# A change to a kernel

A Trainium2 kernel in raw Bass. Each change is traced through the code before it is run; then its result is given, and at the end why.

## The inputs

From the reference program:

~~~python
kernel_name = 'mk_xattn_ffn_d1_seqx_r8_d5d75f'
~~~

The reference program's inputs, by name, type and shape:

~~~text
x: float32 [8, 56, 128]
ctx_1024: float32 [8, 1500, 128]
L0_xattn_Wq: float32 [128, 1024]
L0_xattn_Wk: float32 [128, 1024]
L0_xattn_Wv: float32 [128, 1024]
L0_xattn_Wo: float32 [1024, 128]
L0_ffn_phi_w: float32 [2048, 128]
L0_ffn_phi_b: float32 [2048]
L0_ffn_expert_w: float32 [64, 128, 128]
L0_ffn_expert_b: float32 [64, 128]
~~~

## The kernel

This version passes the check below. Parts that the changes do not touch are left out, as marked.

~~~python
from contextlib import ExitStack
import concourse.bass as bass
from concourse import mybir
F32 = mybir.dt.float32
F32R = mybir.dt.float32r
ALU = mybir.AluOpType
ACT = mybir.ActivationFunctionType
AX = mybir.AxisListType
def xattn_softmoe_kernel(
    nc: bass.Bass,
    x: bass.AP,
    ctx_1024: bass.AP,
    Wq: bass.AP,
    Wk: bass.AP,
    Wv: bass.AP,
    Wo: bass.AP,
    phi_w: bass.AP,
    phi_b: bass.AP,
    expert_w: bass.AP,
    expert_b: bass.AP,
    out: bass.AP,
):
    B, T, D = x.shape
    M = ctx_1024.shape[1]
    INNER = Wq.shape[1]
    DH = 64
    HEADS = INNER // DH
    ROWS = HEADS * T
    NT = ROWS // 128
    NC = 12
    CK = M // NC
    KB = 3
    KW = M // KB
    CPB = NC // KB
    PAIRS = B // 2
    PT = 2 * T
    TOK = B * T
    EPS = 1e-5
    SCALE = DH ** -0.5
    N_EXP, _, H = expert_w.shape
    SLOTS = phi_w.shape[0]
    P_SLOT = SLOTS // N_EXP
    NS = SLOTS // 128
    EPT = 128 // P_SLOT
    NQ = TOK // PT
    LC = SLOTS // 512
    BW = 256
    BR = SLOTS // BW
    assert ROWS == NT * 128 and NT == 7 and M == NC * CK and KW <= 512 and D == 128
    GROUPS = ((0, 3), (3, 7))
    def wait(eng, sem, value):
        if isinstance(value, int) and value <= 0:
            return
        eng.wait_ge(sem, value)
    with ExitStack() as ctx:
        def sem(name):
            return ctx.enter_context(nc.semaphore(name))
        def sb(name, shape, dt=F32):
            return ctx.enter_context(nc.sbuf_tensor(name, shape, dt))
        scores = ctx.enter_context(nc.psum_tensor("scores", [128, KB, 512], F32))
        turned = ctx.enter_context(nc.psum_tensor("turned", [128, 2, 512], F32))
        acc = ctx.enter_context(nc.psum_tensor("acc", [128, 512], F32))
        misc = ctx.enter_context(nc.psum_tensor("misc", [128, 2, 512], F32))
# ... lines 64 to 78 left out
        def at(name, shape, dt, address):
            return nc.alloc_sbuf_tensor_at(name, shape, dt, offset=address)
        def nbytes(shape):
            n = 4
            for d in shape[1:]:
                n *= d
            return n
        def take(name, shape, dt=F32):
            address = place[0]
            place[0] += (nbytes(shape) + 31) // 32 * 32
            return at(name, shape, dt, address), address
        pT_h, pT_h_at = take("pT_h", [128, NT, NC, 128], F32R)
        pT_l, pT_l_at = take("pT_l", [128, NT, NC, 128], F32R)
        TILE = nbytes([1, NC, 128])
# ... lines 93 to 137 left out
        comb = logit
# ... lines 139 to 142 left out
        csum = [at(f"csum{q}", [PT, P_SLOT], F32, stats_at[q] + 640) for q in range(NQ)]
# ... lines 144 to 215 left out
        cmax_dve = sem("cmax_dve")
        dsub_pool = sem("dsub_pool")
        csub_dve = sem("csub_dve")
        csub_pool = sem("csub_pool")
        dexp_act = sem("dexp_act")
        cexp_act = sem("cexp_act")
        dsum_dve = sem("dsum_dve")
        csum_dve = sem("csum_dve")
        drec_dve = sem("drec_dve")
        crec_dve = sem("crec_dve")
        disp_pool = sem("disp_pool")
        comb_pool = sem("comb_pool")
        last_dmax = sem("last_dmax")
        last_dsub = sem("last_dsub")
        last_dexp = sem("last_dexp")
        last_dsum = sem("last_dsum")
        last_drec = sem("last_drec")
        last_disp = sem("last_disp")
        xt_pe = sem("xt_pe")
        combT_pe = sem("combT_pe")
        combT_act = sem("combT_act")
        clip_dve = sem("clip_dve")
        stat_dve = sem("stat_dve")
        mv_dve = sem("mv_dve")
        var_dve = sem("var_dve")
# ... lines 241 to 248 left out
        y2_act = sem("y2_act")
# ... lines 250 to 254 left out
        out_v = out.rearrange("(q b) t d -> (b t) q d", b=2)
        S0, S1, S2, T0, T1, ACC, M0, M1 = range(8)
        def bank(k):
            return [scores[:, 0, :], scores[:, 1, :], scores[:, 2, :], turned[:, 0, :],
                    turned[:, 1, :], acc[:, :], misc[:, 0, :], misc[:, 1, :]][k]
        RING = (T0, T1, S1, S2)
        LOGIT_BANKS = ((M0, M1, M0, M1), (M1, M0, M1, M0), (S1, S2, T0, T1), RING)
        SLOT_BANKS = (S0, ACC, M1, M0)
        def blocks4(ap, w=128):
            return ap[:, 0:4 * w].rearrange("p (h c) -> p h c", h=4)
        def rounds_of_qk(t):
            return min(4, -(-(-(-128 * (t + 1) // T)) // 4))
        LAST = PAIRS - 1
        PARTS = ((0, LAST - 1), (LAST - 1, LAST), (LAST, NQ))
        block = ctx.enter_context(nc.Block())
        @block.sync
        def _(sp):
            sp.dma_start(x_sb[:, :, :], x_v).then_inc(x_in, 16)
            for k in range(KB):
                chunks = slice(CPB * k, CPB * k + CPB)
                sp.dma_start(ctx_raw[:, chunks, :], ctx_v[0][:, chunks, :]).then_inc(ctx0_in[k], 16)
            def load_ctx(b):
                sp.wait_ge(ctxT_pe, KB * b)
                sp.wait_ge(ctx_nat, b)
                sp.dma_start(ctx_raw[:, :, :], ctx_v[b]).then_inc(ctx_in, 16)
            load_ctx(1)
            with sp.Fori(1, PAIRS) as i:
                load_ctx(2 * i)
                load_ctx(2 * i + 1)
            sp.wait_ge(qk_pe, 4 * PAIRS)
            sp.dma_start(phi_sb[:, :, :], phi_w.rearrange("(k p) d -> p k d", p=128)).then_inc(phi_in, 16)
            sp.wait_ge(bias_zero, 1)
            for p in (0, 32):
                sp.dma_start(b_raw[p:p + BR, :], phi_b.rearrange("(c e) -> c e", c=BR)).then_inc(bias_in, 16)
            sp.wait_ge(pv_pe, 2 * B)
            sp.dma_start(ew[:, :, :], expert_w.rearrange("n d h -> d n h")).then_inc(ew_in, 16)
            eb_v = expert_b.rearrange("(k n) h -> n k h", n=EPT)
            for n in range(EPT):
                sp.dma_start(eb[n * P_SLOT:(n + 1) * P_SLOT, :, :],
                             eb_v[n].partition_broadcast(P_SLOT)).then_inc(eb_in, 16)
            for part, (q0, q1) in enumerate(PARTS):
                sp.wait_ge(out_dve, part + 1)
                sp.dma_start(out_v[:, q0:q1, :], out_sb[:, q0:q1, :]).then_inc(stored, 16)
            sp.wait_ge(stored, 16 * len(PARTS))
        @block.gpsimd
        def _(pool):
            gp = nc.gpsimd
            gp.memset(ident[:, :], 0.0).then_inc(zeroed, 1)
            gp.memset(zero[:, :], 0.0).then_inc(zeroed, 1)
            gp.memset(neghalf[:, :], -0.5).then_inc(zeroed, 1)
            pool.wait_ge(zeroed, 3)
            gp.affine_select(out=ident[:, :], in_=ident[:, :], compare_op=ALU.not_equal,
                             fill=1.0, base=0, pattern=[[-1, 128]],
                             channel_multiplier=1).then_inc(ident_ready, 1)
            pool.wait_ge(ident_ready, 1)
            gp.tensor_tensor(pick[:, :], ident[:, 0:BR], ident[:, 32:32 + BR], ALU.add).then_inc(pick_ready, 1)
            def split_ctx(b, a, first=False):
                if first:
                    for k in range(KB):
                        pool.wait_ge(ctx0_in[k], 16)
                else:
                    pool.wait_ge(ctx_in, 16 * b)
                wait(pool, pv_pe, 2 * (b - 1))
                gp.tensor_tensor(ctx_nh[a][:, :, :].rearrange("p j d -> p (j d)"),
                                 ctx_raw[:, :, :].rearrange("p j d -> p (j d)"),
                                 zero[0:CK, :].broadcast_to([CK, NC * D]), ALU.add).then_inc(nat_hi, 1)
                pool.wait_ge(nat_hi, b + 1)
                gp.tensor_tensor(ctx_nl[a][:, :, :], ctx_raw[:, :, :],
                                 ctx_nh[a][:, :, :].bitcast(F32), ALU.subtract).then_inc(ctx_nat, 1)
            def split_qk(i):
                pool.wait_ge(qk_lo, 4 * (i + 1))
                wait(pool, scores_pe, KB * 2 * NT * i)
                gp.tensor_tensor(qk_h[1][:, :, :].rearrange("p h t -> p (h t)"),
                                 qk_raw[:, :, :].rearrange("p h t -> p (h t)"),
                                 zero[:, :].broadcast_to([D, ROWS]), ALU.add).then_inc(qkb_hi, 1)
                pool.wait_ge(qkb_hi, i + 1)
                gp.tensor_tensor(qk_l[1][:, :, :], qk_raw[:, :, :],
                                 qk_h[1][:, :, :].bitcast(F32), ALU.subtract).then_inc(qkb_lo, 1)
            def pair(i):
                split_qk(i)
                split_ctx(2 * i + 1, 1)
                split_ctx(2 * i + 2, 0)
            split_ctx(0, 0, first=True)
            pair(0)
            with pool.Fori(1, LAST) as i:
                pair(i)
            def root(n, q0, q1):
                pool.wait_ge(ln_var, n + 1)
                gp.tensor_tensor(lnrs[:, q0:q1], lnvar[:, q0:q1], neghalf[0:PT, q0:q1],
                                 ALU.pow).then_inc(ln_rs, 1)
            def by_expert(ap):
                return ap[:, :].rearrange("p (n s) -> p n s", n=N_EXP)
            def dispatch_shift(q):
                pool.wait_ge(dmax_dve, q + 1)
                gp.tensor_tensor(by_expert(disp[q]), by_expert(logit[q]),
                                 dmax[q][:, :].unsqueeze(2).broadcast_to([PT, N_EXP, P_SLOT]),
                                 ALU.subtract).then_inc(dsub_pool, 1)
            def dispatch_scale(q):
                pool.wait_ge(drec_dve, q + 1)
                gp.tensor_tensor(by_expert(disp[q]), by_expert(disp[q]),
                                 dsum[q][:, :].unsqueeze(2).broadcast_to([PT, N_EXP, P_SLOT]),
                                 ALU.mult).then_inc(disp_pool, 1)
            def combine_scale(q):
                pool.wait_ge(crec_dve, q + 1)
                gp.tensor_tensor(by_expert(comb[q]), by_expert(comb[q]),
                                 csum[q][:, :].unsqueeze(1).broadcast_to([PT, N_EXP, P_SLOT]),
                                 ALU.mult).then_inc(comb_pool, 1)
            split_qk(LAST)
            pool.wait_ge(qkb_lo, PAIRS)
            gp.memset(b_raw[:, :], 0.0).then_inc(bias_zero, 1)
            root(1, 0, 2)
            split_ctx(B - 1, 1)
            pool.wait_ge(bias_in, 32)
            gp.tensor_tensor(b_hl[:, :], b_raw[:, :], zero[:, :].broadcast_to([128, BW]),
                             ALU.add).then_inc(bias_hi, 1)
            pool.wait_ge(bias_hi, 1)
            gp.tensor_tensor(b_hl[32:64, :], b_raw[32:64, :], b_hl[32:64, :].bitcast(F32),
                             ALU.subtract).then_inc(bias_lo, 1)
            dispatch_shift(0)
            root(2, 2, LAST)
            dispatch_scale(0)
            dispatch_shift(1)
            combine_scale(0)
            dispatch_scale(1)
            root(3, LAST, NQ)
            dispatch_shift(2)
            combine_scale(1)
            dispatch_scale(2)
            pool.wait_ge(cmax_dve, 3)
            gp.tensor_tensor(by_expert(comb[2]), by_expert(logit[2]),
                             cmax[2][:, :].unsqueeze(1).broadcast_to([PT, N_EXP, P_SLOT]),
                             ALU.subtract).then_inc(csub_pool, 1)
            for r in range(4):
                pool.wait_ge(var_dve, r + 1)
                gp.tensor_tensor(xt_rs[:, 4 * r:4 * r + 4], xt_var[:, 4 * r:4 * r + 4], neghalf[:, 0:4],
                                 ALU.pow).then_inc(rs_pool, 1)
                if r == 2:
                    combine_scale(2)
            combine_scale(LAST)
        @block.tensor
        def _(pe):
            mm = nc.tensor.matmul
            tr = nc.tensor.transpose
            def turn_ctx(b, k, m, first=False):
                if first:
                    pe.wait_ge(ctx0_in[k], 16)
                else:
                    pe.wait_ge(ctx_in, 16 * b)
                for c in range(CPB):
                    last = tr(misc[:, m, CK * c:CK * c + CK], ctx_raw[:, CPB * k + c, :], ident[0:CK, 0:CK])
                last.then_inc(ctxT_pe, 1)
            def make_qk(i, r, m):
                for c in range(4):
                    last = mm(misc[:, m, PT * c:PT * c + PT], wqk[:, 4 * r + c, :],
                              xnT[:, bass.ds(i * PT, PT)], start=True, stop=True)
                last.then_inc(qk_pe, 1)
            def turn_weight(w, half, k):
                for c in range(4):
                    j = 4 * half + c
                    last = tr(bank(k)[:, 128 * c:128 * c + 128], w[:, 128 * j:128 * j + 128], ident[:, :])
                last.then_inc(setup_pe, 1)
            def head_products(wT, right, r, k):
                p = DH * (r % 2)
                for c in range(4):
                    j = r // 2 * 4 + c
                    last = mm(bank(k)[:, 128 * c:128 * c + 128], wT[p:p + DH, j, :],
                              right[p:p + DH, j, :], start=True, stop=True)
                last.then_inc(setup_pe, 1)
            pe.wait_ge(ident_ready, 1)
            pe.wait_ge(wq_in, 16)
            turn_weight(wq_sb, 0, S0)
            turn_weight(wq_sb, 1, S1)
            turn_ctx(0, 0, 1, first=True)
            pe.wait_ge(xn_ready, 1)
            for q in range(NQ):
                last = tr(bank(ACC)[:, PT * q:PT * q + PT], xn[:, q, :], ident[0:PT, 0:PT])
            last.then_inc(setup_pe, 1)
            turn_ctx(0, 1, 0, first=True)
# ... lines 433 to 438 left out
            head_products(wqT, wkT, 0, T1)
            head_products(wqT, wkT, 1, ACC)
            pe.wait_ge(setup_act, 3)
            pe.wait_ge(setup_dve, 4)
            pe.wait_ge(ctxT_lo, 2)
            make_qk(0, 0, 0)
            def make_scores(g, a, t):
                wait(pe, exp_act, g)
                rows = slice(128 * t, 128 * t + 128)
                hi = qk_h[a][:, :, :].rearrange("p h t -> p (h t)")[:, rows]
                lo = qk_l[a][:, :, :].rearrange("p h t -> p (h t)")[:, rows]
                for k in range(KB):
                    o = scores[:, k, 0:KW]
                    keys = slice(KW * k, KW * k + KW)
                    mm(o, hi, ctx_th[a][:, keys], start=True, stop=False)
                    mm(o, hi, ctx_tl[a][:, keys], start=False, stop=False)
                    mm(o, lo, ctx_th[a][:, keys], start=False, stop=True).then_inc(scores_pe, 1)
            def turn_probs(g, u, k):
                m = (KB * u + k) % 2
                wait(pe, pT_lo, KB * g + k - 1)
                if k == 0:
                    pe.wait_ge(exp_act, g + 1)
                for c in range(CPB):
                    j = CPB * k + c
                    last = tr(turned[0:CK, m, 128 * c:128 * c + 128], prob[u][:, CK * j:CK * j + CK],
                              ident[:, :])
                last.then_inc(turned_pe, 1)
# ... lines 466 to 479 left out
            def spread_rden(a, grp, m):
                t0, t1 = GROUPS[grp]
                for t in range(t0, t1):
                    last = tr(misc[:, m, 128 * (t - t0):128 * (t - t0) + 128],
                              rden[:, a * NT + t:a * NT + t + 1].broadcast_to([128, 128]), ident[:, :])
                last.then_inc(rbc_pe, 1)
            def project(r):
                for h in range(8 * r, 8 * r + 8):
                    last = mm(misc[:, 0, 0:PT].rearrange("p (b t) -> p b t", b=2), wvo[:, h, :],
                              oT[:, :, h, :], start=(h == 0), stop=(h == HEADS - 1))
                return last
            def turn_phi(n, k):
                for c in range(4):
                    last = tr(bank(k)[:, 128 * c:128 * c + 128], phi_sb[:, 4 * n + c, :], ident[:, :])
                last.then_inc(phi_pe, 1)
            def turn_y(q0, q1, k):
                for q in range(q0, q1):
                    last = tr(bank(k)[0:PT, D * (q - q0):D * (q - q0) + D], yT[:, PT * q:PT * q + PT], ident[:, :])
                last.then_inc(yturn_pe, 1)
            def turn_x2n(n, q0, q1, k):
                pe.wait_ge(x2n_dve, n)
                for q in range(q0, q1):
                    last = tr(bank(k)[:, PT * (q - q0):PT * (q - q0) + PT], x2n[:, q, :], ident[0:PT, 0:PT])
                last.then_inc(x2nT_pe, 1)
            def logits(q, c):
                o = bank(LOGIT_BANKS[q][c])[0:PT, :]
                mm(o, x2nT[:, PT * q:PT * q + PT], phiT[:, 512 * c:512 * c + 512], start=True, stop=False)
                for e in range(512 // BW):
                    row = 512 // BW * c + e
                    last = mm(o[:, BW * e:BW * e + BW], pick[:, row:row + 1].broadcast_to([128, PT]),
                              b_hl[:, :], start=False, stop=(e == 512 // BW - 1))
                last.then_inc(logit_pe, 1)
# ... lines 512 to 568 left out
            def half(i, a, first=False, last=False):
                b = i * 2 + a
                ending = isinstance(i, int) and i == LAST
                for t in range(NT):
# ... lines 573 to 649 left out
                    if 2 <= t <= 4 and not last and not first:
                        k = t - 2
                        if k == 2:
                            pe.wait_ge(ctxT_lo, KB * (b + 1) + 1)
                        elif k == 1:
                            wait(pe, rbc_act, b * 2)
                        elif a == 0:
                            pe.wait_ge(qk_lo, (i + 1) * 4)
                        else:
# ... lines 659 to 674 left out
                    if t == 6:
# ... lines 676 to 678 left out
                        if a == 0:
                            pe.wait_ge(ctxT_lo, KB * (b + 1) + 3)
                            if ending:
                                pe.wait_ge(logit_act, 2)
                        elif not last:
                            pe.wait_ge(qk_lo, (i + 1) * 4 + 3)
                        else:
# ... lines 686 to 693 left out
                half(i, 1)
            half(LAST, 0)
            half(LAST, 1, last=True)
            def slots_in(q, r):
                for k in range(4 * r, 4 * r + 4):
                    last = mm(bank(SLOT_BANKS[r])[:, 128 * (k % 4):128 * (k % 4) + 128],
                              disp[q][:, 128 * k:128 * k + 128], x2n[:, q, :],
                              start=(q == 0 and k % 4 == 0), stop=(q == LAST),
                              skip_group_check=True)
                if q == LAST:
                    last.then_inc(xt_pe, 1)
            def turn_comb(q):
                pe.wait_ge(comb_pool, q + 1)
                for r in range(4):
                    n = 4 * q + r
                    if q == 0:
                        pe.wait_ge(logit_act, 3 * LC + r + 1)
                    elif q == 2:
                        pe.wait_ge(xtT_act, r + 1)
                    else:
                        pe.wait_ge(combT_act, n - 3)
                    for c in range(4):
                        k = 4 * r + c
                        last = tr(bank(RING[r])[:, PT * c:PT * c + PT], comb[q][:, 128 * k:128 * k + 128],
                                  ident[0:PT, 0:PT])
                    last.then_inc(combT_pe, 1)
            G = B * NT
            turn_probs(G - 1, 1, 0)
            turn_probs(G - 1, 1, 1)
            pe.wait_ge(x2nT_act, 2)
# ... lines 724 to 736 left out
            pe.wait_ge(y_act, PAIRS)
            turn_y(LAST, NQ, M0)
            slots_in(0, 1)
            pe.wait_ge(rbc_act, 2 * B)
            slots_in(0, 2)
            turn_x2n(3, LAST, NQ, M0)
            pe.wait_ge(x2nT_act, 3)
            pe.wait_ge(logit_act, 3 * LC)
            for c in range(LC):
                logits(3, c)
            slots_in(0, 3)
            turn_comb(0)
            pe.wait_ge(disp_pool, 2)
            for r in range(4):
                slots_in(1, r)
            turn_comb(1)
            pe.wait_ge(disp_pool, 3)
            for r in range(4):
# ... lines 755 to 758 left out
            def turn_xt(r):
                pe.wait_ge(combT_act, 4 + r + 1)
                pe.wait_ge(tanh_act, 4 * r + 4)
                for c in range(4):
                    last = tr(bank(RING[r])[:, 128 * c:128 * c + 128], xt[:, 4 * r + c, :], ident[:, :])
                last.then_inc(xtT_pe, 1)
            def experts(r):
                pe.wait_ge(xtT_act, r + 1)
                for k in range(4 * r, 4 * r + 4):
                    for e in range(EPT):
                        p = slice(P_SLOT * e, P_SLOT * e + P_SLOT)
                        last = mm(bank(SLOT_BANKS[r])[p, 128 * (k % 4):128 * (k % 4) + 128],
                                  xtT[:, k, p], ew[:, EPT * k + e, :], start=True, stop=True)
                last.then_inc(yt_pe, 1)
            def combine(part, r):
                pe.wait_ge(yt_dve, max(r, part) + 1)
                tokens = slice(PT * PARTS[part][0], PT * PARTS[part][1])
                o = bank(SLOT_BANKS[part])[:, 0:tokens.stop - tokens.start]
                for k in range(4 * r, 4 * r + 4):
                    last = mm(o, yt[:, k, :], combT[:, k, tokens], start=(k == 0), stop=(k == NS - 1))
                if r == 3:
                    last.then_inc(y2_pe, 1)
            def turn_y2(part):
                pe.wait_ge(y2_act, part + 1)
                q0, q1 = PARTS[part]
                for q in range(q0, q1):
                    last = tr(bank(RING[part])[0:PT, D * (q - q0):D * (q - q0) + D],
                              y2T[:, PT * q:PT * q + PT], ident[:, :])
                last.then_inc(y2turn_pe, 1)
            pe.wait_ge(ew_in, 16)
            for r in range(4):
                turn_xt(r)
                experts(r)
                if r >= 1:
                    combine(0, r - 1)
            turn_comb(2)
            combine(0, 3)
            for r in range(4):
                pe.wait_ge(combT_act, 8 + r + 1)
                combine(1, r)
            turn_comb(3)
            for r in range(4):
                pe.wait_ge(combT_act, 12 + r + 1)
                combine(2, r)
                if r < 2:
                    turn_y2(r)
            turn_y2(2)
        @block.scalar
        def _(act):
            act.dma_start(wq_sb[:, :], Wq).then_inc(wq_in, 16)
            act.dma_start(wk_sb[:, :], Wk).then_inc(wk_in, 16)
            act.dma_start(wv_sb[:, :], Wv).then_inc(wvo_in, 16)
            act.dma_start(wo_sb[:, :, :], Wo.rearrange("(j p) n -> p j n", p=128)).then_inc(wvo_in, 16)
            act.wait_ge(ln_var, 1)
            nc.scalar.activation(lnvar[:, :], lnvar[:, :], ACT.Sqrt).then_inc(ln_std, 1)
            def copy_out(n, dst, k, scale=None):
                act.wait_ge(setup_pe, n)
                if scale:
                    return nc.scalar.mul(dst, blocks4(bank(k)), scale).then_inc(setup_act, 1)
                return nc.scalar.copy(dst, blocks4(bank(k))).then_inc(setup_act, 1)
            def hi_ctx(b, a, k, m):
                act.wait_ge(ctxT_pe, KB * b + (k + 1))
                nc.scalar.copy(ctx_th[a][:, KW * k:KW * k + KW], misc[:, m, 0:KW]).then_inc(ctxT_hi, 1)
            def hi_qk(i, r, m):
                act.wait_ge(qk_pe, i * 4 + (r + 1))
                if r == 0:
                    wait(act, qkb_lo, i)
                both = misc[:, m, 0:4 * PT].rearrange("p (h b t) -> p b h t", h=4, b=2)
                nc.scalar.copy(qk_raw[:, 4 * r:4 * r + 4, :], both[:, 1])
                nc.scalar.copy(qk_h[0][:, 4 * r:4 * r + 4, :], both[:, 0]).then_inc(qk_hi, 1)
            def hi_probs(g, u, t, k):
                act.wait_ge(turned_pe, KB * g + (k + 1))
                nc.scalar.copy(pT_h[0:CK, t, CPB * k:CPB * k + CPB, :],
                               turned[0:CK, (KB * u + k) % 2, :].rearrange("p (c r) -> p c r", c=CPB)
                               ).then_inc(pT_hi, 1)
            def exp_tile(g, u, a, t):
                act.wait_ge(negmax_dve, g + 1)
                nc.scalar.activation(prob[u][:, :].rearrange("p (k w) -> p k w", k=KB), scores[:, :, 0:KW],
                                     ACT.Exp, bias=negmax[:, u:u + 1],
                                     accum_out=den[:, a * NT + t:a * NT + t + 1]).then_inc(exp_act, 1)
            def copy_rbc(n, grp, m):
                act.wait_ge(rbc_pe, n)
                wait(act, oT_dve, n - 1)
                w = 128 * (GROUPS[grp][1] - GROUPS[grp][0])
                nc.scalar.copy(rbc[:, 0:w], misc[:, m, 0:w]).then_inc(rbc_act, 1)
            def copy_y(i):
                act.wait_ge(y_pe, i + 1)
                nc.scalar.copy(yT[:, bass.ds(i * PT, PT)], misc[:, 0, 0:PT]).then_inc(y_act, 1)
            def copy_phi(n, k):
                act.wait_ge(phi_pe, n + 1)
                nc.scalar.copy(phiT[:, 512 * n:512 * n + 512], bank(k)).then_inc(phi_cp, 1)
            def copy_x2nT(n, q0, q1, k):
                act.wait_ge(x2nT_pe, n)
                nc.scalar.copy(x2nT[:, PT * q0:PT * q1], bank(k)[:, 0:PT * (q1 - q0)]).then_inc(x2nT_act, 1)
            def copy_logits(q, c):
                act.wait_ge(logit_pe, LC * q + c + 1)
                nc.scalar.copy(logit[q][:, 512 * c:512 * c + 512],
                               bank(LOGIT_BANKS[q][c])[0:PT, :]).then_inc(logit_act, 1)
            def copy_combT(q):
                for r in range(4):
                    act.wait_ge(combT_pe, 4 * q + r + 1)
                    nc.scalar.copy(combT[:, 4 * r:4 * r + 4, PT * q:PT * q + PT],
                                   blocks4(bank(RING[r]), PT)).then_inc(combT_act, 1)
            def dispatch_exp(q):
                act.wait_ge(dsub_pool, q + 1)
                nc.scalar.activation(disp[q][:, :], disp[q][:, :], ACT.Exp).then_inc(dexp_act, 1)
            def last_dispatch_exp(c):
                cols = slice(512 * c, 512 * c + 512)
                act.wait_ge(last_dsub, c + 1)
                nc.scalar.activation(disp[LAST][:, cols], disp[LAST][:, cols], ACT.Exp).then_inc(last_dexp, 1)
            def combine_exp(q):
                if q == 2:
                    act.wait_ge(csub_pool, 1)
                else:
                    act.wait_ge(csub_dve, min(q, 2) + 1)
                nc.scalar.activation(comb[q][:, :], comb[q][:, :], ACT.Exp).then_inc(cexp_act, 1)
            def early(a, t, mid):
                at_ = (a, t, mid)
# ... lines 877 to 880 left out
                if at_ == (0, 2, True):
                    copy_phi(2, M0)
                if at_ == (0, 3, True):
                    copy_phi(3, M0)
                if at_ == (0, 4, True):
                    copy_x2nT(1, 0, 2, M1)
# ... lines 887 to 905 left out
                if at_ == (1, 5, False):
                    combine_exp(0)
            def half(i, a, first=False, last=False):
                b = i * 2 + a
# ... lines 910 to 960 left out
            half(0, 1)
            with act.Fori(1, LAST) as i:
                half(i, 0)
                half(i, 1)
            half(LAST, 0)
            half(LAST, 1, last=True)
            G = B * NT
# ... lines 968 to 976 left out
            copy_y(LAST)
            combine_exp(1)
            copy_x2nT(3, LAST, NQ, M0)
            copy_logits(3, 0)
            copy_logits(3, 1)
# ... lines 982 to 985 left out
            last_dispatch_exp(1)
            copy_combT(0)
            last_dispatch_exp(2)
            last_dispatch_exp(3)
            copy_combT(1)
            def tanh_slots(r):
                act.wait_ge(nb_dve, r + 1)
                for k in range(4 * r, 4 * r + 4):
                    nc.scalar.activation(xt[:, k, :], xt[:, k, :], ACT.Tanh, bias=xt_nb[:, k:k + 1],
                                         scale=xt_rs[:, k:k + 1]).then_inc(tanh_act, 1)
            def copy_xtT(r):
                act.wait_ge(xtT_pe, r + 1)
                nc.scalar.copy(xtT[:, 4 * r:4 * r + 4, :], blocks4(bank(RING[r]))).then_inc(xtT_act, 1)
            def copy_y2(part):
                q0, q1 = PARTS[part]
                act.wait_ge(y2_pe, part + 1)
                nc.scalar.copy(y2T[:, PT * q0:PT * q1],
                               bank(SLOT_BANKS[part])[:, 0:PT * (q1 - q0)]).then_inc(y2_act, 1)
            tanh_slots(0)
            tanh_slots(1)
            copy_xtT(0)
            combine_exp(2)
            tanh_slots(2)
            copy_xtT(1)
            combine_exp(3)
            tanh_slots(3)
            copy_xtT(2)
            copy_xtT(3)
            copy_combT(2)
            copy_y2(0)
            copy_y2(1)
            copy_combT(3)
            copy_y2(2)
        @block.vector
        def _(dve):
            v = nc.vector
            def layernorm(n, src, q0, q1):
                for q in range(q0, q1):
                    s = v.bn_stats(lnbuf[:, q, :], src[:, q, :])
                s.then_inc(ln_stat, 1)
                dve.wait_ge(ln_stat, n + 1)
                for q in range(q0, q1):
                    s = v.bn_aggr(lnmv[:, q, :], lnbuf[:, q, :])
                s.then_inc(ln_mv, 1)
                dve.wait_ge(ln_mv, n + 1)
                v.tensor_scalar_add(lnvar[:, q0:q1], lnmv[:, q0:q1, 1], EPS).then_inc(ln_var, 1)
                if n == 0:
                    dve.wait_ge(ln_std, 1)
                    v.reciprocal(lnrs[:, :], lnvar[:, :]).then_inc(ln_rs, 1)
            def layernorm_apply(n, src, dst, q0, q1, done):
                dve.wait_ge(ln_rs, n + 1)
                if n == 1:
                    dve.wait_ge(qkb_lo, PAIRS)
                for q in range(q0, q1):
                    s = v.tensor_scalar(dst[:, q, :], src[:, q, :], lnmv[:, q, 0:1], lnrs[:, q:q + 1],
                                        ALU.subtract, ALU.mult)
                s.then_inc(done, 1)
            dve.wait_ge(x_in, 16)
            layernorm(0, x_sb, 0, NQ)
            layernorm_apply(0, x_sb, xn, 0, NQ, xn_ready)
            def copy_out(n, dst, k, scale=None):
                dve.wait_ge(setup_pe, n)
                if scale:
                    return v.tensor_scalar(dst, blocks4(bank(k)), scale, None, ALU.mult).then_inc(setup_dve, 1)
                return v.tensor_copy(dst, blocks4(bank(k))).then_inc(setup_dve, 1)
            def lo_ctx(b, a, k, m):
                dve.wait_ge(ctxT_hi, KB * b + (k + 1))
                cols = slice(KW * k, KW * k + KW)
                v.tensor_tensor(ctx_tl[a][:, cols], misc[:, m, 0:KW], ctx_th[a][:, cols].bitcast(F32),
                                ALU.subtract).then_inc(ctxT_lo, 1)
            def lo_qk(i, r, m):
                dve.wait_ge(qk_hi, i * 4 + (r + 1))
                both = misc[:, m, 0:4 * PT].rearrange("p (h b t) -> p b h t", h=4, b=2)
                hs = slice(4 * r, 4 * r + 4)
                v.tensor_tensor(qk_l[0][:, hs, :], both[:, 0], qk_h[0][:, hs, :].bitcast(F32),
                                ALU.subtract).then_inc(qk_lo, 1)
            def row_max(g, u):
                for k in range(KB):
                    dve.wait_ge(scores_pe, KB * g + (k + 1))
                    m = v.tensor_reduce(bankmax[:, u, k:k + 1], scores[:, k, 0:KW], AX.X, ALU.max)
                m.then_inc(bmax_dve, 1)
                dve.wait_ge(bmax_dve, g + 1)
                v.tensor_reduce(negmax[:, u:u + 1], bankmax[:, u, :], AX.X, ALU.max,
                                negate=True).then_inc(negmax_dve, 1)
            def lo_probs(g, u, t, k):
                dve.wait_ge(pT_hi, KB * g + (k + 1))
                dst = slice(CPB * k, CPB * k + CPB)
                v.tensor_tensor(pT_l[0:CK, t, dst, :],
                                turned[0:CK, (KB * u + k) % 2, :].rearrange("p (c r) -> p c r", c=CPB),
                                pT_h[0:CK, t, dst, :].bitcast(F32), ALU.subtract).then_inc(pT_lo, 1)
            def invert(g, a, grp):
                t0, t1 = GROUPS[grp]
                dve.wait_ge(exp_act, g)
                v.reciprocal(rden[:, a * NT + t0:a * NT + t1], den[:, a * NT + t0:a * NT + t1]
                             ).then_inc(rden_dve, 1)
            def normalise(n, a, grp):
                dve.wait_ge(rbc_act, n)
                dve.wait_ge(pv_pe, n)
                t0, t1 = GROUPS[grp]
                w = 128 * (t1 - t0)
                v.tensor_tensor(oT_cols[:, a, 128 * t0:128 * t1], acc[:, 0:w], rbc[:, 0:w],
                                ALU.mult).then_inc(oT_dve, 1)
            def residual(n, q0, q1, k):
                dve.wait_ge(yturn_pe, n)
                v.tensor_tensor(x_sb[:, q0:q1, :], x_sb[:, q0:q1, :],
                                bank(k)[0:PT, 0:D * (q1 - q0)].rearrange("p (q d) -> p q d", d=D),
                                ALU.add).then_inc(x1_dve, 1)
                dve.wait_ge(x1_dve, n)
                layernorm(n, x_sb, q0, q1)
            def by_expert(ap):
                return ap.rearrange("p (n s) -> p n s", s=P_SLOT)
            def by_slot(ap):
                return ap.rearrange("p (n s) -> p s n", s=P_SLOT)
            def dispatch_max(q):
                dve.wait_ge(logit_act, LC * (q + 1))
                v.tensor_reduce(dmax[q][:, :], by_expert(logit[q][:, :]), AX.X, ALU.max).then_inc(dmax_dve, 1)
            def combine_max(q):
                dve.wait_ge(logit_act, LC * (q + 1))
                v.tensor_reduce(cmax[q][:, :], by_slot(logit[q][:, :]), AX.X, ALU.max).then_inc(cmax_dve, 1)
            def combine_shift(q):
                dve.wait_ge(cmax_dve, q + 1)
                if q < LAST:
                    dve.wait_ge(dsub_pool, q + 1)
                v.tensor_tensor(by_expert(comb[q][:, :]), by_expert(logit[q][:, :]),
                                cmax[q][:, :].unsqueeze(1).broadcast_to([PT, N_EXP, P_SLOT]),
                                ALU.subtract).then_inc(csub_dve, 1)
            def dispatch_sum(q):
                dve.wait_ge(dexp_act, q + 1)
                v.tensor_reduce(dsum[q][:, :], by_expert(disp[q][:, :]), AX.X, ALU.add).then_inc(dsum_dve, 1)
                dve.wait_ge(dsum_dve, q + 1)
                v.reciprocal(dsum[q][:, :], dsum[q][:, :]).then_inc(drec_dve, 1)
            def combine_sum(q):
                dve.wait_ge(cexp_act, q + 1)
                v.tensor_reduce(csum[q][:, :], by_slot(comb[q][:, :]), AX.X, ALU.add).then_inc(csum_dve, 1)
                dve.wait_ge(csum_dve, q + 1)
                v.reciprocal(csum[q][:, :], csum[q][:, :]).then_inc(crec_dve, 1)
            EPB = N_EXP // LC
            def last_part(c):
                cols, experts = slice(512 * c, 512 * c + 512), slice(EPB * c, EPB * c + EPB)
                return (by_expert(logit[LAST][:, cols]), by_expert(disp[LAST][:, cols]),
                        dmax[LAST][:, experts], dsum[LAST][:, experts])
            def last_shift(c):
                lg, dp, mx, _ = last_part(c)
                dve.wait_ge(logit_act, LC * LAST + c + 1)
                v.tensor_reduce(mx, lg, AX.X, ALU.max).then_inc(last_dmax, 1)
                dve.wait_ge(last_dmax, c + 1)
                v.tensor_tensor(dp, lg, mx.unsqueeze(2).broadcast_to([PT, EPB, P_SLOT]),
                                ALU.subtract).then_inc(last_dsub, 1)
            def last_scale(c):
                _, dp, _, sm = last_part(c)
                dve.wait_ge(last_dexp, c + 1)
                v.tensor_reduce(sm, dp, AX.X, ALU.add).then_inc(last_dsum, 1)
                dve.wait_ge(last_dsum, c + 1)
                v.reciprocal(sm, sm).then_inc(last_drec, 1)
                dve.wait_ge(last_drec, c + 1)
                v.tensor_tensor(dp, dp, sm.unsqueeze(2).broadcast_to([PT, EPB, P_SLOT]),
                                ALU.mult).then_inc(last_disp, 1)
            def early(a, t):
                if (a, t) == (0, 1):
                    residual(1, 0, 2, M0)
                if (a, t) == (0, 2):
                    layernorm_apply(1, x_sb, x2n, 0, 2, x2n_dve)
                if (a, t) == (1, 1):
                    dispatch_max(0)
                if (a, t) == (1, 2):
                    residual(2, 2, LAST, M0)
                if (a, t) == (1, 3):
                    layernorm_apply(2, x_sb, x2n, 2, LAST, x2n_dve)
                    combine_max(0)
                if (a, t) == (1, 4):
                    combine_shift(0)
# ... lines 1157 to 1160 left out
            def half(i, a, first=False, last=False):
                b = i * 2 + a
                ending = isinstance(i, int) and i == LAST
                for t in range(NT):
# ... lines 1165 to 1182 left out
                    if first:
# ... lines 1184 to 1187 left out
                        if t == 1:
                            copy_out(11, wvT[:, 4:8, :], ACC)
                            lo_qk(0, 3, 1)
                        if t == 2:
                            copy_out(13, wvo[:, 8:16:2, :], M0)
                            lo_ctx(1, 1, 0, 1)
                        if t == 3:
# ... lines 1195 to 1203 left out
                    if t == 5:
                        invert(b * NT + 3, a, 0)
            copy_out(1, wqT[:, 0:4, :], S0)
            lo_ctx(0, 0, 0, 1)
            dve.wait_ge(setup_pe, 3)
            v.tensor_copy(xnT[:, :], bank(ACC)[:, 0:TOK]).then_inc(setup_dve, 1)
            lo_ctx(0, 0, 1, 0)
            copy_out(4, wkT[:, 0:4, :], S2)
            lo_ctx(0, 0, 2, 1)
            copy_out(7, wqk[:, 1:8:2, :], ACC, SCALE)
            lo_qk(0, 0, 0)
            half(0, 0, first=True)
# ... lines 1216 to 1221 left out
            G = B * NT
            invert(G, 1, 1)
            lo_probs(G - 1, 1, NT - 1, 0)
            lo_probs(G - 1, 1, NT - 1, 1)
            normalise(2 * B - 1, 1, 0)
            lo_probs(G - 1, 1, NT - 1, 2)
            combine_max(1)
            combine_sum(0)
            combine_shift(1)
            normalise(2 * B, 1, 1)
            dispatch_sum(1)
            dispatch_max(2)
            residual(3, LAST, NQ, M0)
            layernorm_apply(3, x_sb, x2n, LAST, NQ, x2n_dve)
            combine_sum(1)
            def slot_stats(r):
                ks = slice(4 * r, 4 * r + 4)
                dve.wait_ge(xt_pe, r + 1)
                v.tensor_scalar(xt[:, ks, :], blocks4(bank(SLOT_BANKS[r])), -33000.0, 65000.0,
                                ALU.max, ALU.min).then_inc(clip_dve, 1)
                dve.wait_ge(clip_dve, r + 1)
                for k in range(4 * r, 4 * r + 4):
                    s = v.bn_stats(xt_st[:, k, :], xt[:, k, :])
                s.then_inc(stat_dve, 1)
                dve.wait_ge(stat_dve, r + 1)
                for k in range(4 * r, 4 * r + 4):
                    s = v.bn_aggr(xt_mv[:, k, :], xt_st[:, k, :])
                s.then_inc(mv_dve, 1)
                dve.wait_ge(mv_dve, r + 1)
                v.tensor_scalar_add(xt_var[:, ks], xt_mv[:, ks, 1], EPS).then_inc(var_dve, 1)
            def slot_bias(r):
                ks = slice(4 * r, 4 * r + 4)
                dve.wait_ge(rs_pool, r + 1)
                v.scalar_tensor_tensor(xt_nb[:, ks], xt_mv[:, ks, 0], -1.0, xt_rs[:, ks],
                                       ALU.mult, ALU.mult).then_inc(nb_dve, 1)
            def add_expert_bias(r):
                dve.wait_ge(yt_pe, r + 1)
                v.tensor_tensor(yt[:, 4 * r:4 * r + 4, :], blocks4(bank(SLOT_BANKS[r])),
                                eb[:, 4 * r:4 * r + 4, :], ALU.add).then_inc(yt_dve, 1)
            last_shift(0)
            last_shift(1)
            dispatch_sum(2)
            last_scale(0)
            last_shift(2)
            last_scale(1)
            last_shift(3)
            last_scale(2)
            last_scale(3)
            combine_max(2)
            slot_stats(0)
            combine_max(LAST)
            slot_bias(0)
            slot_stats(1)
            combine_shift(LAST)
            slot_bias(1)
            slot_stats(2)
            slot_bias(2)
            combine_sum(2)
            slot_stats(3)
            slot_bias(3)
            dve.wait_ge(eb_in, 16 * EPT)
            add_expert_bias(0)
            add_expert_bias(1)
            combine_sum(LAST)
            add_expert_bias(2)
            add_expert_bias(3)
            for part, (q0, q1) in enumerate(PARTS):
                dve.wait_ge(y2turn_pe, part + 1)
                v.tensor_tensor(out_sb[:, q0:q1, :], x_sb[:, q0:q1, :],
                                bank(RING[part])[0:PT, 0:D * (q1 - q0)].rearrange("p (q d) -> p q d", d=D),
                                ALU.add).then_inc(out_dve, 1)
_INS = ['x', 'ctx_1024', 'L0_xattn_Wq', 'L0_xattn_Wk', 'L0_xattn_Wv', 'L0_xattn_Wo',
        'L0_ffn_phi_w', 'L0_ffn_phi_b', 'L0_ffn_expert_w', 'L0_ffn_expert_b']
_OUTS = [((8, 56, 128), 'float32')]
def kernel(**inputs):
    import numpy as _np
    import concourse.bacc as _bacc
    from concourse import mybir as _mybir
    from concourse.bass_utils import run_bass_kernel_spmd as _run
    nc = _bacc.Bacc("TRN2", target_bir_lowering=False, num_devices=1)
    arrays, args = {}, []
    for name in _INS:
        a = _np.ascontiguousarray(inputs[name])
        arrays[f"in_{name}_dram"] = a
        args.append(nc.dram_tensor(f"in_{name}_dram", a.shape, _mybir.dt.from_np(a.dtype), kind="ExternalInput").ap())
    for i, (shape, dtype) in enumerate(_OUTS):
        dt = _mybir.dt.from_np(_np.dtype(dtype))
        args.append(nc.dram_tensor(f"out_{i}_dram", shape, dt, kind="ExternalOutput").ap())
# ... lines 1310 to 1314 left out
~~~

## The check

Each version is built for the chip and then run in the instruction-level simulator with its race detector on. The run must end, and the outputs must be finite and agree with the reference within bounds. A version can fail by a data race, a semaphore race, a deadlock, NaN or inf, wrong values, a read of memory that it has not written, or a refusal by the build. The simulator fills memory that was never written with NaN and refuses most reads of bytes that still belong to an earlier tile.

## Change 1, to the kernel above

~~~diff
--- before.py
+++ after.py
@@ -225,6 +225,7 @@
         crec_dve = sem("crec_dve")
         disp_pool = sem("disp_pool")
         comb_pool = sem("comb_pool")
+        comb_dve = sem("comb_dve")
         last_dmax = sem("last_dmax")
         last_dsub = sem("last_dsub")
         last_dexp = sem("last_dexp")
@@ -265,7 +266,10 @@
         def rounds_of_qk(t):
             return min(4, -(-(-(-128 * (t + 1) // T)) // 4))
         LAST = PAIRS - 1
-        PARTS = ((0, LAST - 1), (LAST - 1, LAST), (LAST, NQ))
+        COMB_ORDER = (0, 1, LAST, 2)
+        HALF = SLOTS // 2
+        OUT_BANKS = (M0, S0, ACC)
+        PARTS = ((0, LAST - 1), (LAST, NQ), (LAST - 1, LAST))
         block = ctx.enter_context(nc.Block())
         @block.sync
         def _(sp):
@@ -354,10 +358,11 @@
                 gp.tensor_tensor(by_expert(disp[q]), by_expert(disp[q]),
                                  dsum[q][:, :].unsqueeze(2).broadcast_to([PT, N_EXP, P_SLOT]),
                                  ALU.mult).then_inc(disp_pool, 1)
-            def combine_scale(q):
-                pool.wait_ge(crec_dve, q + 1)
-                gp.tensor_tensor(by_expert(comb[q]), by_expert(comb[q]),
-                                 csum[q][:, :].unsqueeze(1).broadcast_to([PT, N_EXP, P_SLOT]),
+            def combine_scale(q, end=SLOTS):
+                pool.wait_ge(crec_dve, COMB_ORDER.index(q) + 1)
+                part = comb[q][:, 0:end].rearrange("p (n s) -> p n s", s=P_SLOT)
+                gp.tensor_tensor(part, part,
+                                 csum[q][:, :].unsqueeze(1).broadcast_to([PT, end // P_SLOT, P_SLOT]),
                                  ALU.mult).then_inc(comb_pool, 1)
             split_qk(LAST)
             pool.wait_ge(qkb_lo, PAIRS)
@@ -389,8 +394,8 @@
                 gp.tensor_tensor(xt_rs[:, 4 * r:4 * r + 4], xt_var[:, 4 * r:4 * r + 4], neghalf[:, 0:4],
                                  ALU.pow).then_inc(rs_pool, 1)
                 if r == 2:
-                    combine_scale(2)
-            combine_scale(LAST)
+                    combine_scale(LAST)
+            combine_scale(2, HALF)
         @block.tensor
         def _(pe):
             mm = nc.tensor.matmul
@@ -703,12 +708,14 @@
                 if q == LAST:
                     last.then_inc(xt_pe, 1)
             def turn_comb(q):
-                pe.wait_ge(comb_pool, q + 1)
+                pe.wait_ge(comb_pool, COMB_ORDER.index(q) + 1)
                 for r in range(4):
-                    n = 4 * q + r
+                    n = 4 * COMB_ORDER.index(q) + r
+                    if q == 2 and r == 2:
+                        pe.wait_ge(comb_dve, 1)
                     if q == 0:
                         pe.wait_ge(logit_act, 3 * LC + r + 1)
-                    elif q == 2:
+                    elif q == LAST:
                         pe.wait_ge(xtT_act, r + 1)
                     else:
                         pe.wait_ge(combT_act, n - 3)
@@ -782,26 +789,29 @@
                 pe.wait_ge(y2_act, part + 1)
                 q0, q1 = PARTS[part]
                 for q in range(q0, q1):
-                    last = tr(bank(RING[part])[0:PT, D * (q - q0):D * (q - q0) + D],
+                    last = tr(bank(OUT_BANKS[part])[0:PT, D * (q - q0):D * (q - q0) + D],
                               y2T[:, PT * q:PT * q + PT], ident[:, :])
                 last.then_inc(y2turn_pe, 1)
             pe.wait_ge(ew_in, 16)
             for r in range(4):
                 turn_xt(r)
                 experts(r)
-                if r >= 1:
-                    combine(0, r - 1)
+                if r >= 2:
+                    combine(0, r - 2)
+            turn_comb(LAST)
+            combine(0, 2)
+            combine(0, 3)
             turn_comb(2)
-            combine(0, 3)
             for r in range(4):
                 pe.wait_ge(combT_act, 8 + r + 1)
                 combine(1, r)
-            turn_comb(3)
+                if r == 1:
+                    turn_y2(0)
             for r in range(4):
                 pe.wait_ge(combT_act, 12 + r + 1)
                 combine(2, r)
-                if r < 2:
-                    turn_y2(r)
+                if r == 1:
+                    turn_y2(1)
             turn_y2(2)
         @block.scalar
         def _(act):
@@ -856,7 +866,7 @@
                                bank(LOGIT_BANKS[q][c])[0:PT, :]).then_inc(logit_act, 1)
             def copy_combT(q):
                 for r in range(4):
-                    act.wait_ge(combT_pe, 4 * q + r + 1)
+                    act.wait_ge(combT_pe, 4 * COMB_ORDER.index(q) + r + 1)
                     nc.scalar.copy(combT[:, 4 * r:4 * r + 4, PT * q:PT * q + PT],
                                    blocks4(bank(RING[r]), PT)).then_inc(combT_act, 1)
             def dispatch_exp(q):
@@ -1001,20 +1011,20 @@
                 act.wait_ge(y2_pe, part + 1)
                 nc.scalar.copy(y2T[:, PT * q0:PT * q1],
                                bank(SLOT_BANKS[part])[:, 0:PT * (q1 - q0)]).then_inc(y2_act, 1)
+            combine_exp(2)
             tanh_slots(0)
+            copy_xtT(0)
             tanh_slots(1)
-            copy_xtT(0)
-            combine_exp(2)
+            combine_exp(LAST)
+            copy_xtT(1)
             tanh_slots(2)
-            copy_xtT(1)
-            combine_exp(3)
+            copy_xtT(2)
             tanh_slots(3)
-            copy_xtT(2)
             copy_xtT(3)
+            copy_combT(LAST)
+            copy_y2(0)
             copy_combT(2)
-            copy_y2(0)
             copy_y2(1)
-            copy_combT(3)
             copy_y2(2)
         @block.vector
         def _(dve):
@@ -1117,7 +1127,7 @@
             def combine_sum(q):
                 dve.wait_ge(cexp_act, q + 1)
                 v.tensor_reduce(csum[q][:, :], by_slot(comb[q][:, :]), AX.X, ALU.add).then_inc(csum_dve, 1)
-                dve.wait_ge(csum_dve, q + 1)
+                dve.wait_ge(csum_dve, COMB_ORDER.index(q) + 1)
                 v.reciprocal(csum[q][:, :], csum[q][:, :]).then_inc(crec_dve, 1)
             EPB = N_EXP // LC
             def last_part(c):
@@ -1234,6 +1244,7 @@
             residual(3, LAST, NQ, M0)
             layernorm_apply(3, x_sb, x2n, LAST, NQ, x2n_dve)
             combine_sum(1)
+            combine_max(2)
             def slot_stats(r):
                 ks = slice(4 * r, 4 * r + 4)
                 dve.wait_ge(xt_pe, r + 1)
@@ -1267,7 +1278,6 @@
             last_shift(3)
             last_scale(2)
             last_scale(3)
-            combine_max(2)
             slot_stats(0)
             combine_max(LAST)
             slot_bias(0)
@@ -1276,19 +1286,23 @@
             slot_bias(1)
             slot_stats(2)
             slot_bias(2)
-            combine_sum(2)
+            combine_sum(LAST)
             slot_stats(3)
             slot_bias(3)
             dve.wait_ge(eb_in, 16 * EPT)
             add_expert_bias(0)
+            combine_sum(2)
+            dve.wait_ge(crec_dve, NQ)
+            v.tensor_tensor(by_expert(comb[2][:, HALF:]), by_expert(comb[2][:, HALF:]),
+                            csum[2][:, :].unsqueeze(1).broadcast_to([PT, N_EXP // 2, P_SLOT]),
+                            ALU.mult).then_inc(comb_dve, 1)
             add_expert_bias(1)
-            combine_sum(LAST)
             add_expert_bias(2)
             add_expert_bias(3)
             for part, (q0, q1) in enumerate(PARTS):
                 dve.wait_ge(y2turn_pe, part + 1)
                 v.tensor_tensor(out_sb[:, q0:q1, :], x_sb[:, q0:q1, :],
-                                bank(RING[part])[0:PT, 0:D * (q1 - q0)].rearrange("p (q d) -> p q d", d=D),
+                                bank(OUT_BANKS[part])[0:PT, 0:D * (q1 - q0)].rearrange("p (q d) -> p q d", d=D),
                                 ALU.add).then_inc(out_dve, 1)
 _INS = ['x', 'ctx_1024', 'L0_xattn_Wq', 'L0_xattn_Wk', 'L0_xattn_Wv', 'L0_xattn_Wo',
         'L0_ffn_phi_w', 'L0_ffn_phi_b', 'L0_ffn_expert_w', 'L0_ffn_expert_b']
~~~

### Trace

1. Hunks in order:
   - A new semaphore `comb_dve`.
   - `COMB_ORDER = (0, 1, LAST, 2)`, `HALF`, and `OUT_BANKS = (M0, S0, ACC)`. `PARTS` becomes (0,2), (3,4), (2,3).
   - Pool: `combine_scale` gets an `end` and an indexed wait. LAST is scaled at r == 2, then the lower half of `comb[2]`.
   - PE: `turn_comb` gets indexed counts, a `comb_dve` wait and `xtT_act` for LAST. `turn_y2` writes `OUT_BANKS`, and the closing loops are reordered.
   - Scalar: `copy_combT` gets indexed counts, and the tail is reordered.
   - Vector: the `csum_dve` wait is indexed, `combine_max(2)` moves up, `combine_sum(LAST)` and (2) swap, a multiply on the upper half of `comb[2]` is added, and output reads use `OUT_BANKS`.

2. Constants. The output shape gives B=8, T=56, D=128, so PAIRS=4, LAST=3, PT=112, TOK=448 and NQ=4. `LOGIT_BANKS` has four entries per row and `range(4)` walks the slots in groups of 512, so SLOTS is 2048, LC=4, NS=16 and HALF=1024. All four q values appear once in `COMB_ORDER`. The three `PARTS` cover q 0-1, 3 and 2, once each, so every output row is stored.

3. Do the exponential counts still name the right tile? `cexp_act` rises in the order `combine_exp` 0, 1, 2, LAST. `combine_sum(LAST)` waits for 4 and `combine_sum(2)` for 3, by `q + 1`, so both match. On the way in, `combine_exp(2)` waits `csub_pool` 1 and `combine_exp(LAST)` waits `csub_dve` min(3,2)+1 = 3. Vector shifts 0, 1 and LAST give exactly 3.

4. `csum_dve` and `crec_dve` now rise in the order 0, 1, LAST, 2. The wait `COMB_ORDER.index(q) + 1` gives 3 for LAST and 4 for 2. Pool waits the same 3 and 4 on `crec_dve`. `comb_pool` becomes 3 after LAST and 4 after the half of 2, and `turn_comb` waits for those. Each semaphore has one producing engine, so no other increment can meet these waits.

5. Is `cmax_dve` disturbed by the earlier `combine_max(2)`? The order remains 0, 1, 2, LAST. Pool waits 3 and `combine_shift(LAST)` waits 4. `combine_max(2)` needs `logit_act` 12, already required by `dispatch_max(2)` above it. Pool overwrites `logit[2]` (which is `comb[2]`) only after `cmax_dve` 3, hence after both Vector reads. This closes.

6. The split multiply of `comb[2]`. Vector reduces the whole tile, waits `csum_dve` 4, takes the reciprocal, then `dve.wait_ge(crec_dve, NQ)` waits 4 before reading `csum[2]`. The wait matters: the Trainium skill on VectorE says the drain does not make a same-engine read-after-write safe. Pool starts on columns 0-1023 only after `crec_dve` 4, so the reduction has finished. Vector writes 1024-2047. The bytes are disjoint, and both only read `csum[2]`.

7. Does PE read each half after its writer? For r=0, k runs 0-3; r=1 ends at column 1023. At r=2, k=8 starts at column 1024, and `pe.wait_ge(comb_dve, 1)` precedes it. The lower half is covered by `comb_pool` 4. Shapes: `end // P_SLOT` blocks on Pool and `N_EXP // 2` on Vector both equal 1024/P_SLOT. Operands are SBUF on both engines, so Pool touches no PSUM.

8. RING bank reuse. `turn_comb(LAST)` has n = 8..11 and waits `xtT_act` r+1, meaning the last `turn_xt(r)` contents of `RING[r]` were copied. `turn_comb(2)` has n = 12..15 and waits `combT_act` 9..12, meaning LAST's copy of that same bank. Scalar's `copy_combT(LAST)` waits `combT_pe` 9..12 and `copy_combT(2)` 13..16. The consumers follow: `combine(1, r)` waits 9+r and uses tokens 336-447 (q=3); `combine(2, r)` waits 13+r and uses 224-335 (q=2).

9. A suspicion: `turn_y2(0)` writes M0, which `experts(3)` filled and `add_expert_bias(3)` reads. Is that read finished? `combine(0, 3)` waits `yt_dve` max(3,0)+1 = 4 earlier on PE, which is that read's completion. The open accumulation of `combine(1)` stands in ACC; the Trainium skill on PSUM limits a start flag's clearing to the bank written, so transposes into M0 leave ACC's bits alone.

10. `turn_y2(1)` writes S0 amid `combine(2)`, which accumulates in M1. S0's result was read by `copy_y2(0)`; `pe.wait_ge(y2_act, 2)` implies it. `turn_y2(2)` writes ACC after `y2_act` 3, hence after `copy_y2(1)`. Vector reads M0, S0, ACC at `y2turn_pe` 1, 2, 3, with no later writer of any of them.

11. Can the reordered tails wait in a circle? Scalar: `combine_exp(2)` needs Pool's shift, which needs `dispatch_scale(2)` and so Vector's `dispatch_sum(2)`; these need no tanh. The `dispatch_exp(2)` call lies in left-out lines, unchanged by the diff. `copy_xtT(0)` needs `turn_xt(0)`, which needs `tanh_act` 4, issued just before. `combine_exp(LAST)` needs `combine_shift(LAST)`, which Vector issues before `slot_bias(1)`, itself already required by `tanh_slots(1)`.

12. Vector then blocks in `combine_sum(LAST)` until `cexp_act` 4, before `slot_stats(3)`. Pool at r=2 has already given `rs_pool` 3, blocks in `combine_scale(LAST)` for `crec_dve` 3, then serves r=3 after `slot_stats(3)`. `slot_bias(3)` follows. PE may sit in `combine(0, 0)` after `experts(2)`, waiting `yt_dve` 1. Reaching that increment on Vector requires `yt_pe` 1 and `rs_pool` 4, neither of which needs a later PE instruction.

13. Next, Vector's `combine_sum(2)` needs only `cexp_act` 3, so `add_expert_bias(1)` proceeds with `yt_pe` 2. PE's `turn_xt(3)` needs `tanh_act` 16; Scalar reaches it after `copy_xtT(2)`, whose transposes precede `combine(0, 0)`. `copy_y2(0)` needs `combine(0, 3)`, issued before `turn_comb(2)`, while `copy_combT(LAST)` precedes it on Scalar. `turn_y2(0)` needs `y2_act` 1, before `copy_combT(2)`. `turn_y2(1)` needs `y2_act` 2, after `combine(1, 3)`. No cycle.

14. Aliasing: `y2T` is now written before `turn_comb(2)` has necessarily finished reading `comb[2]`, which formerly came first. The placement of `y2T` is in left-out lines, and no printed line puts the two together. `yt` and `xtT` could already be written before `comb[2]` was read. One added semaphore against the 256 on the core, of which some are reserved, is small.

15. Forecast: all recounted waits match their producers and each reused bank is released by a wait. The riskiest new access is PE reading `comb[2]` from two writers, closed by `pe.wait_ge(comb_dve, 1)` together with `comb_pool` 4. A pass is expected, with the unseen addresses as the residual doubt.

Verdict before the run: it passes the check (chance of passing: 89 in 100).

### Result

The version passed the check.

## Why change 1 passed

A near version failed with a data race:

~~~text
PsumBankConflict: PSUM bank conflict (core 0): PE WRITE(turned) and the earlier Activation READ(turned) both use PSUM bank 3, partitions 0-31, and nothing orders them: the earlier instruction is Activation instruction #380 and engine PE is only synchronized with Activation instructions through #379.
Prior Instruction I-3696 : ACT TensorCopy wait:S[combT_pe]>=13 out=[dt.float32@combT_110_set+224:[[7168, 128], [448, 4], [1, 112]]] in=[dt.float32@turned_set:[[1024, 128], [1, 448]]]  update:S[combT_act]++1
[cut]
~~~

From that version to this one:

~~~diff
--- before.py
+++ after.py
@@ -269,4 +269,5 @@
         COMB_ORDER = (0, 1, LAST, 2)
         HALF = SLOTS // 2
+        OUT_BANKS = (M0, S0, ACC)
         PARTS = ((0, LAST - 1), (LAST, NQ), (LAST - 1, LAST))
         block = ctx.enter_context(nc.Block())
@@ -789,5 +790,5 @@
                 q0, q1 = PARTS[part]
                 for q in range(q0, q1):
-                    last = tr(bank(RING[part])[0:PT, D * (q - q0):D * (q - q0) + D],
+                    last = tr(bank(OUT_BANKS[part])[0:PT, D * (q - q0):D * (q - q0) + D],
                               y2T[:, PT * q:PT * q + PT], ident[:, :])
                 last.then_inc(y2turn_pe, 1)
@@ -1302,5 +1303,5 @@
                 dve.wait_ge(y2turn_pe, part + 1)
                 v.tensor_tensor(out_sb[:, q0:q1, :], x_sb[:, q0:q1, :],
-                                bank(RING[part])[0:PT, 0:D * (q1 - q0)].rearrange("p (q d) -> p q d", d=D),
+                                bank(OUT_BANKS[part])[0:PT, 0:D * (q1 - q0)].rearrange("p (q d) -> p q d", d=D),
                                 ALU.add).then_inc(out_dve, 1)
 _INS = ['x', 'ctx_1024', 'L0_xattn_Wq', 'L0_xattn_Wk', 'L0_xattn_Wv', 'L0_xattn_Wo',
~~~

It could most easily have broken where `turn_y2(0)` moves into the `combine(1, r)` loop. There PE has waited only for `combT_act` 12 (the last wait of `turn_comb(2)`) and `y2_act` 1, while Scalar's `copy_combT(2)` may still be reading T0.

In the near version, `bank(RING[part])` sent `turn_y2(0)` to T0, PSUM bank 3. The message shows Activation #380, waiting `combT_pe` >= 13 and reading `turned`, so it is the first copy of `copy_combT(2)`. PE is synchronized only through #379, which by Scalar's order is `copy_y2(0)`. The PE instruction's name is cut off; likely it is `turn_y2(0)`. The earlier kernel kept T0 safe because `turn_y2(0)` stood after `pe.wait_ge(combT_act, 12 + r + 1)` with r = 0, that is 13.

Here `OUT_BANKS = (M0, S0, ACC)` avoids the ring. M0's last reader, `add_expert_bias(3)`, is covered by `pe.wait_ge(yt_dve, max(r, part) + 1)` = 4 in `combine(0, 3)`. S0 and ACC are released by `y2_act` from `copy_y2(0)` and `copy_y2(1)`.

The deciding rule is in the message and the PSUM skill page: two engines must not use one bank and quadrant unordered. The page says such a collision raises an error on trn2. The near version on a chip is not run.

The trace in hindsight. Steps 9 and 10 decided it: `yt_dve` 4 frees M0 and `y2_act` frees S0 and ACC, and the recount agrees. Step 8 recounts the RING waits correctly, 9 to 12 for `turn_comb(2)`, but the trace does not say that T0 would still be in use at `turn_y2(0)`, the hazard the near run shows. Step 11 relied on the left-out `dispatch_exp(2)` call, and step 14 on the left-out address of `y2T`. The pass settles both for the simulator; it shows nothing about the chip.

To carry over. When an output transpose is moved ahead of a later round of ring copies, check that PE has waited for the last read of the very bank it now writes; a wait for its own source data does not cover that when the read comes after the copy that makes the source, as `copy_combT(2)` comes after `copy_y2(0)`.
